# A change to a kernel

A Trainium2 kernel in raw Bass. Each change is traced through the code before it is run; then its result is given, and at the end why.

## The inputs

From the reference program:

~~~python
kernel_name = 'mk_audio_tower_d1_tok_audfeat768_r4_c40f69'
~~~

The reference program's inputs, by name, type and shape:

~~~text
x: float32 [64, 256, 192]
L0_tok_Wq: float32 [8, 16]
L0_tok_bq: float32 [8]
L0_tok_Wkv: float32 [16, 16]
L0_tok_bkv: float32 [8]
L0_attn_Wq: float32 [192, 768]
L0_attn_Wk: float32 [192, 192]
L0_attn_Wv: float32 [192, 192]
L0_attn_Wo: float32 [768, 192]
L0_ffn_in_weight: float32 [768, 192]
L0_ffn_in_bias: float32 [768]
L0_ffn_out_weight: float32 [768, 192]
~~~

## The kernel

This version passes the check below. Parts that the changes do not touch are left out, as marked.

~~~python
from contextlib import ExitStack
import numpy as np
import concourse.bass as bass
from concourse import mybir
ALU = mybir.AluOpType
ACT = mybir.ActivationFunctionType
F32 = mybir.dt.float32
F32R = mybir.dt.float32r
BF16 = mybir.dt.bfloat16
AX_X = mybir.AxisListType.X
P = 128
D = 192
D2 = D - P
DP = 2 * P
T = 16
T2 = T // 2
NH, NKV, HD = 12, 3, 64
REP = NH // NKV
DQ, DKV = NH * HD, NKV * HD
BANKW = 384
HALF = HD // 2
HID = 768
NM = HID // P
# ... lines 24 to 27 left out
SLOT = {h: h if h < 8 else (8, 9, 10, 11)[h - 8] for h in range(NH)}
# ... lines 29 to 47 left out
def program(nc, x, w_tok, b_tok, bq_row, w_att1, w_att2, wo, w_in1, w_in2, b_in, w_out,
            c_ident, c_rope_c, c_rope_s, c_rope_qc, c_rope_qs, c_mask, c_blk, out):
    NSEQ = x.shape[0]
    NP = NSEQ // 2
    with ExitStack() as ctx:
        def sb(name, shape, dt=F32):
            return ctx.enter_context(nc.sbuf_tensor(name, shape, dt))
        def sem(name):
            return ctx.enter_context(nc.semaphore(name))
        RING = [ctx.enter_context(nc.psum_tensor(f"ring{a}", [P, 1536], F32)) for a in range(2)]
        B6 = ctx.enter_context(nc.psum_tensor("bank6", [P, 512], F32))
        B7 = ctx.enter_context(nc.psum_tensor("bank7", [P, 512], F32))
# ... lines 60 to 66 stand in the diff
        bias_sc = sb("bias_sc", [P, 1])
        w_raw1, w_raw2 = sb("w_raw1", [P, 1152]), sb("w_raw2", [P, 1152])
        WH1, WL1, W2S = (sb(n, [P, 1152], F32R) for n in ("WH1", "WL1", "W2S"))
# ... lines 70 to 72 left out
        b_hid, wout_sb = sb("b_hid", [P, NM]), sb("wout_sb", [P, NM, D])
# ... lines 74 to 76 left out
        t_q = sb("t_q", [P, 2, D])
        t_s, t_e, t_a, t_aT = (sb(n, [P, 2, P]) for n in ("t_s", "t_e", "t_a", "t_aT"))
        t_neg, t_sum, t_rs = (sb(n, [P, 2]) for n in ("t_neg", "t_sum", "t_rs"))
        t_v, h_next, h_cur = (sb(n, [P, 2, D]) for n in ("t_v", "h_next", "h_cur"))
# ... lines 81 to 83 left out
        rot_c, rot_s = sb("rot_c", [P, 2, DQ + DKV]), sb("rot_s", [P, 2, DQ + DKV])
        q_tok, k_tok = sb("q_tok", [P, 2, DQ]), sb("k_tok", [P, 2, DP])
        qkT = sb("qkT", [P, 2, DQ + DP])
# ... lines 87 to 93 stand in the diff
        G, out_sb = sb("G", [P, NM, 2 * P]), sb("out_sb", [P, 2, D])
# ... lines 95 to 100 stand in the diff
        tqk_out, s_masked, s_max = (sem(n) for n in ("tqk_out", "s_masked", "s_max"))
        t_exp, t_rcp, t_norm = sem("t_exp"), sem("t_rcp"), sem("t_norm")
        aT_out, vq_out, h_out = sem("aT_out"), sem("vq_out"), sem("h_out")
        ln1_st, ln1_mv, ln1_ve, ln1_rs, xn_out = (
            sem(n) for n in ("ln1_st", "ln1_mv", "ln1_ve", "ln1_rs", "xn_out"))
        h_kept = sem("h_kept")
        xT_mm, XH_out, XL_out = sem("xT_mm"), sem("XH_out"), sem("XL_out")
        qkv_mm = sem("qkv_mm")
        rot_out = sem("rot_out")
        v_out, q_out = sem("v_out"), sem("q_out")
# ... lines 111 to 119 stand in the diff
        hid_mm = sem("hid_mm")
        gelu_out = sem("gelu_out")
        ffn_mm, res_out, stored = sem("ffn_mm"), sem("res_out"), sem("stored")
        x_dram = x.rearrange("s (i r) d -> s r i d", i=2)
        block = ctx.enter_context(nc.Block())
        def need(eng, s, value):
            if not isinstance(value, int) or value > 0:
                eng.wait_ge(s, value)
        def wait_apart(eng, passed, *waits):
            for s, v in waits:
                need(eng, s, v)
            eng.sem_inc(passed, 1)
# ... lines 132 to 140 left out
        def _(sp):
            for dst, src in ((wrep[:].rearrange("p j s -> p (j s)"), w_tok), (blk[:], c_blk), (bias_rows[:], b_tok),
                             (bqk_row[:, 0:P], bq_row)):
                sp.dma_start(dst, src).then_inc(s_w1, 16)
            def step(p, att, tok, ffn):
                if tok:
                    n = p + 1
                    need(sp, h_mm, n)
                    for a in range(2):
                        rows = x_dram[bass.ds(2 * n + a, 1)].rearrange("o r i d -> (o r) i d")
                        sp.dma_start(x_sb[:, :, a, :], rows).then_inc(x_loaded, 16)
                        sp.dma_start(x2_sb[:, :, a * D2:(a + 1) * D2], rows[:, :, P:D]).then_inc(x_loaded, 16)
                if ffn:
                    n = p - 1
                    sp.wait_ge(res_out, n + 1)
                    for k in range(2):
                        sp.dma_start(out[bass.ds(2 * n, 2), k * D2:(k + 1) * D2].rearrange("a r d -> r a d"),
                                     out_sb[(1 - k) * D2:(2 - k) * D2]).then_inc(stored, 16)
            step(-1, False, True, False)
            for dst, src in ((smask, c_mask), (ident, c_ident), (rope_c, c_rope_c), (rope_s, c_rope_s),
                             (rope_qc, c_rope_qc), (rope_qs, c_rope_qs)):
                sp.dma_start(dst[:], src).then_inc(s_const, 16)
# ... lines 163 to 168 left out
            sp.wait_ge(stored, 32 * NP)
        @block.scalar
        def _(act):
            act.wait_ge(x_loaded, 64)
            for dst, src in ((w_raw1, w_att1), (w_raw2, w_att2)):
                act.dma_start(dst[:], src).then_inc(s_w2, 16)
            for dst, src in ((win_raw[:, 0:HID], w_in1), (win_raw[:, HID:2 * HID], w_in2), (b_hid[:], b_in),
                             (wo_sb[:], wo.rearrange("(m r) d -> r m d", r=P)),
                             (wout_sb[:], w_out.rearrange("(m r) d -> r m d", r=P))):
                act.dma_start(dst, src).then_inc(s_w3, 16)
            act.wait_ge(s_w2, 16 * 2)
            nc.scalar.copy(WH1[:], w_raw1[:]).then_inc(s_hi, 1)
# ... lines 181 to 248 stand in the diff
                    if isinstance(p, int) and p == -1:
# ... lines 250 to 261 stand in the diff
                    wait_apart(pool, pool_passed, (ln2_mv, done))
                    nc.gpsimd.tensor_scalar(ve2[:, a:a + 1], mv2[:, a, 1:2], EPS, None, ALU.add).then_inc(ln2_ve, 1)
# ... lines 264 to 302 stand in the diff
                    pool.wait_ge(ln1_ve, n + 1)
# ... lines 304 to 309 stand in the diff
            dve.wait_ge(s_w1, 16 * 4)
            nc.vector.tensor_scalar(wrep[:, 0, :], wrep[:, 0, :], TOK_SCALE, None, ALU.mult).then_inc(s_scaled, 1)
            nc.vector.tensor_scalar(bias_sc[:], bias_rows[:, 0:1], TOK_SCALE, None, ALU.mult).then_inc(s_scaled, 1)
            nc.vector.tensor_scalar(bqk_row[:, 0:P], bqk_row[:, 0:P], TOK_SCALE, None, ALU.mult).then_inc(s_scaled, 1)
            nc.vector.memset(bqk_row[:, P:DP], 0.0).then_inc(s_scaled, 1)
            dve.wait_ge(s_scaled, 4)
            blk_v = blk[:].rearrange("p (b s) -> p b s", s=T2)
            for j, dst in ((0, bd_qk[:, 0:P // 2]), (1, bd_qk[:, P // 2:P]),
                           (2, bd_vqv[:, 0]), (0, bd_vqv[:, 1]), (2, bd_vqv[:, 2])):
                nc.vector.tensor_tensor(dst.rearrange("p (b s) -> p b s", s=T2), blk_v,
                                        wrep[:, j:j + 1, :].broadcast_to([P, 8, T2]), ALU.mult).then_inc(s_bd, 1)
            def attention_lo():
                dve.wait_ge(s_hi, 2)
                nc.vector.tensor_tensor(WL1[:], w_raw1[:], WH1[:].bitcast(F32), ALU.subtract).then_inc(s_lo, 1)
                nc.vector.tensor_tensor(W2S[D2:P, :], w_raw2[D2:P, :], W2S[D2:P, :].bitcast(F32),
                                        ALU.subtract).then_inc(s_lo, 1)
            def ffn_lo():
                dve.wait_ge(s_hi, 4)
                nc.vector.tensor_tensor(FL1[:], win_raw[:, 0:HID], FH1[:].bitcast(F32), ALU.subtract).then_inc(s_lo, 1)
                nc.vector.tensor_tensor(F2S[D2:P, :], win_raw[D2:P, HID:2 * HID], F2S[D2:P, :].bitcast(F32),
                                        ALU.subtract).then_inc(s_lo, 1)
            def stats(src, st, mv, a, s_st, s_mv, done):
                nc.vector.bn_stats(st[:, a, :], src[:, a, :]).then_inc(s_st, 1)
                wait_apart(dve, dve_passed, (s_st, done))
                nc.vector.bn_aggr(mv[:, a, :], st[:, a, :]).then_inc(s_mv, 1)
            def normalise(src, mean_var, rs, dst, a):
                nc.vector.tensor_scalar(dst[:, a, 0:D], src[:, a, :], mean_var[:, a, 0:1], rs[:, a:a + 1],
                                        ALU.subtract, ALU.mult)
                return nc.vector.tensor_scalar(dst[:, a, D:DP], src[:, a, P:D], mean_var[:, a, 0:1], rs[:, a:a + 1],
                                               ALU.subtract, ALU.mult)
            def step(p, att, tok, ffn):
                n = p + 1
                def rotate(a, banks):
                    if banks[0] == 0:
                        need(dve, q_out, 8 * (p - 1) + 4 * a + 4)
                    for b in banks:
                        heads = 6 if b < 2 else NKV
                        src = RING[a][:, 512 * b:512 * b + heads * HD]
                        c = slice(b * BANKW, b * BANKW + heads * HD)
                        dve.wait_ge(qkv_mm, 6 * p + 3 * a + b + 1)
                        cos_t, sin_t = (rope_qc, rope_qs) if b < 2 else (rope_c, rope_s)
                        cos = cos_t[:].rearrange("p (o d) -> p o d", o=1).broadcast_to([P, heads, HD])
                        sin = sin_t[:].rearrange("p (o t d) -> p o t d", o=1, t=2).broadcast_to([P, heads, 2, HALF])
                        nc.vector.tensor_tensor(rot_c[:, a, c].rearrange("p (h d) -> p h d", d=HD),
                                                src.rearrange("p (h d) -> p h d", d=HD), cos, ALU.mult)
                        nc.vector.tensor_tensor(rot_s[:, a, c].rearrange("p (h t d) -> p h t d", t=2, d=HALF),
                                                src.rearrange("p (h t d) -> p h t d", t=2, d=HALF)[:, :, ::-1, :],
                                                sin, ALU.mult).then_inc(rot_out, 1)
                def v_out_of_psum(a):
                    need(dve, pv_mm, 4 * (p - 1) + 2 * a + 2)
                    nc.vector.tensor_copy(v_tok[:, a], RING[a][:, 1024 + DKV:1024 + 2 * DKV]).then_inc(v_out, 1)
                def key_max(a):
                    for g in range(NKV):
                        dve.wait_ge(sc_mm, 6 * p + 3 * a + (2, 1, 3)[g])
                        nc.vector.tensor_reduce(
# ... lines 365 to 400 stand in the diff
                        dve.wait_ge(s_bd, 5)
# ... lines 402 to 411 stand in the diff
                    dve.wait_ge(s_mm, n + 1)
                    for a, bank in enumerate((B6, B7)):
                        nc.vector.tensor_tensor(t_s[:, a, :], bank[:, 2 * D:2 * D + P], smask[:],
                                                ALU.add).then_inc(s_masked, 1)
# ... lines 416 to 422 stand in the diff
                    dve.wait_ge(t_exp, 2 * n + 2)
                    nc.vector.reciprocal(t_rs[:], t_sum[:]).then_inc(t_rcp, 1)
                    dve.wait_ge(t_rcp, n + 1)
                    for a in range(2):
                        nc.vector.tensor_scalar(t_a[:, a, :], t_e[:, a, :], t_rs[:, a:a + 1], None,
# ... lines 428 to 433 stand in the diff
                    nc.vector.tensor_tensor(h_next[:], B6[:, 0:2 * D].rearrange("p (a d) -> p a d", a=2), t_q[:],
                                            ALU.add).then_inc(h_out, 1)
                    dve.wait_ge(h_out, n + 1)
                    for a in range(2):
                        nc.vector.bn_stats(st1[:, a, :], h_next[:, a, :]).then_inc(ln1_st, 1)
# ... lines 439 to 457 stand in the diff
                                            XH[:].rearrange("p a c -> p (a c)").bitcast(F32),
                                            ALU.subtract).then_inc(XL_out, 1)
                if att:
# ... lines 461 to 467 stand in the diff
            def group(out_ap, terms):
                for i, (lhsT, rhs) in enumerate(terms):
                    last = nc.tensor.matmul(out_ap, lhsT, rhs, start=(i == 0), stop=(i == len(terms) - 1))
                return last
# ... lines 472 to 478 stand in the diff
                    for b in banks:
                        c = slice(b * BANKW, (b + 1) * BANKW)
                        group(RING[a][:, 512 * b:512 * b + BANKW],
                              ((x1h, WH1[:, c]), (x1h, WL1[:, c]), (x1l, WH1[:, c]),
                               (x2h, W2S[:, c]), (x2l, W2S[:, c]))).then_inc(qkv_mm, 1)
                def qk_turned(a):
                    for t in range(8):
                        if t in (0, 3, 6):
                            pe.wait_ge(q_out, 8 * p + 4 * a + (1, 2, 4)[t // 3])
                        src = q_tok[:, a, t * P:(t + 1) * P] if t < 6 else k_tok[:, a, (t - 6) * P:(t - 5) * P]
                        last = nc.tensor.transpose(RING[a][:, t * P:(t + 1) * P], src, ident[:])
# ... lines 490 to 495 stand in the diff
                        last = nc.tensor.matmul(B6[:, a * D:(a + 1) * D], G[:, m, a * P:(a + 1) * P], wout_sb[:, m, :],
                                                start=(m == 0), stop=(m == NM - 1))
                    last.then_inc(ffn_mm, 1)
                def scores(a):
                    pe.wait_ge(qT_out, 4 * p + 2 * a + 2)
                    pe.wait_ge(v_out, 2 * p + a + 1)
                    for h in SCORE_ORDER:
                        t, half = divmod(HEADS.index(h), 2)
                        if h == 10:
                            pe.wait_ge(low_mm, 2 * p + a + 1)
                        rows, s, k0 = slice(half * HD, (half + 1) * HD), SLOT[h], DQ + (P if h >= 8 else 0)
                        last = nc.tensor.matmul(RING[a][:, s * P:(s + 1) * P], qkT[rows, a, t * P:(t + 1) * P],
                                                qkT[rows, a, k0:k0 + P], start=True, stop=True)
                        if h in BANK_ENDS:
# ... lines 510 to 523 stand in the diff
                            last = nc.tensor.matmul(RING[a][k * HD:(k + 1) * HD, 512 * b:512 * b + n_cols],
                                                    v_tok[:, a, g * HD:(g + 1) * HD], src, start=True, stop=True)
                        last.then_inc(pv_mm, 1)
                def ffn_first():
# ... lines 528 to 534 stand in the diff
                            c = slice(m * P, (m + 1) * P)
                            h1h, h2h = (HH[:, k].rearrange("p a t -> p (a t)") for k in range(2))
                            h1l, h2l = (HL[:, k].rearrange("p a t -> p (a t)") for k in range(2))
                            for i, (w, h) in enumerate(((FH1, h1h), (FL1, h1h), (F2S, h2h), (FH1, h1l), (F2S, h2l))):
                                if m == 0 and i == 3:
                                    pe.wait_ge(HL_out, p)
                                last = nc.tensor.matmul(bank[:, (m % 2) * DP:(m % 2 + 1) * DP], w[:, c], h,
                                                        start=(i == 0), stop=(i == 4))
                        last.then_inc(hid_mm, 1)
                qk_columns = (slice(1, 3), slice(0, 4, 3))
                def tok_qk_rest():
                    pe.wait_ge(x_loaded, 64 * (n + 1))
                    if isinstance(p, int) and p >= 0:
                        need(pe, XL_out, n)
                    for i in range(2):
# ... lines 550 to 556 stand in the diff
                            last = nc.tensor.matmul(dst, x_sb[:, i, a, 0:P], bd_qk[:], start=True, stop=True)
                    last.then_inc(qkT_mm, 1)
                def tok_v_scores():
                    pe.wait_ge(tqk_out, n + 1)
                    for i, bank in enumerate((B6, B7)):
                        nc.tensor.matmul(bank[:, 0:2 * D], bd_vqv[:, i:i + 2].rearrange("p b c -> p (b c)"),
                                         x_sb[:, i].rearrange("p a d -> p (a d)"), start=True, stop=True)
                    for a, bank in enumerate((B6, B7)):
                        own = slice(a * D2, (a + 1) * D2)
                        last = group(bank[:, 2 * D:2 * D + P], (
                            (qkT1[:, a, 0:P], qkT1[:, a, P:DP]), (qkT2[own, 0:P], qkT2[own, P:DP])))
# ... lines 568 to 573 stand in the diff
                        pe.wait_ge(t_norm, 2 * n + a + 1)
                        last = nc.tensor.transpose(B7[:, a * P:(a + 1) * P], t_a[:, a, :], ident[:])
                    last.then_inc(aT_mm, 1)
                def tok_h():
                    pe.wait_ge(aT_out, n + 1)
                    for a in range(2):
                        last = nc.tensor.matmul(B6[:, a * D:(a + 1) * D], t_aT[:, a, :], t_v[:, a, :],
                                                start=True, stop=True)
                    last.then_inc(h_mm, 1)
                def x_turned():
                    for a in range(2):
                        pe.wait_ge(xn_out, 2 * n + a + 1)
                        nc.tensor.transpose(B7[:, a * DP:a * DP + P], xn[:, a, 0:P], ident[:])
                        last = nc.tensor.transpose(B7[:, a * DP + P:(a + 1) * DP], xn[:, a, P:DP], ident[:])
# ... lines 588 to 605 stand in the diff
                if first == "tok":
                    pe.wait_ge(s_bd, 5)
                if first == "att":
                    pe.wait_ge(s_lo, 2)
                if first == "ffn":
                    pe.wait_ge(s_lo, 4)
                if att:
# ... lines 613 to 660 stand in the diff
    w_att = np.concatenate([Wq[:, order], Wk, Wv], axis=1)
    w_in = in_weight.T
# ... lines 663 to 691 left out
~~~

## The check

Each version is built for the chip and then run in the instruction-level simulator with its race detector on. The run must end, and the outputs must be finite and agree with the reference within bounds. A version can fail by a data race, a semaphore race, a deadlock, NaN or inf, wrong values, a read of memory that it has not written, or a refusal by the build. The simulator fills memory that was never written with NaN and refuses most reads of bytes that still belong to an earlier tile. The race detector takes semaphore waits and drains, with what follows from them, as order. Queue order serves between TensorE's matmuls and transposes, except in the row-tile case below; on another engine it does not order a compute instruction's write after an earlier compute instruction's read, whatever the distance. It also counts as data races, when nothing orders them, two engines on one PSUM bank and 32-partition quadrant, reads included; two matmuls from different row tiles of one tiling mode into one bank and quadrant; and two Pool instructions in which different Q7 cores both read or both write the same 16 partitions, the cores being counted from each operand's start partition. A wait on an engine's compute instruction covers its earlier compute instructions. Most reads of SBUF or PSUM bytes last written under another tensor's name are refused, padding included.

## Change 1, to the kernel above

~~~diff
--- before.py
+++ after.py
@@ -60,7 +60,7 @@
         ident, rope_c, rope_s = sb("ident", [P, P]), sb("rope_c", [P, HD]), sb("rope_s", [P, HD])
         rope_qc, rope_qs = sb("rope_qc", [P, HD]), sb("rope_qs", [P, HD])
         smask, blk = sb("smask", [P, P]), sb("blk", [P, P // 2])
-        half_neg, neg_one, warm = sb("half_neg", [P, 2]), sb("neg_one", [P, REP]), sb("warm", [P, 1])
+        half_neg, warm = sb("half_neg", [P, 2]), sb("warm", [P, 2])
         wrep = sb("wrep", [P, 3, T2])
         bd_qk, bd_vqv = sb("bd_qk", [P, P]), sb("bd_vqv", [P, 3, P // 2])
         bqk_row, bias_rows = sb("bqk_row", [P, DP]), sb("bias_rows", [P, 2])
@@ -87,7 +87,7 @@
         m_neg, e_sum, e_rcp = (sb(n, [P, 2, NH]) for n in ("m_neg", "e_sum", "e_rcp"))
         E, ET = sb("E", [P, 2, NH * P]), sb("ET", [P, 2, NH * P])
         v_tok, OT = sb("v_tok", [P, 2, DKV]), sb("OT", [P, 2, DQ])
-        h2 = sb("h2", [P, 2, D])
+        h2, h2_kept = sb("h2", [P, 2, D]), sb("h2_kept", [P, 2, D])
         st2, mv2, ve2, rs2 = sb("st2", [P, 2, 6]), sb("mv2", [P, 2, 2]), sb("ve2", [P, 2]), sb("rs2", [P, 2])
         hn = sb("hn", [P, 2, DP])
         HH, HL = sb("HH", [P, 2, 2, P], F32R), sb("HL", [P, 2, 2, P], F32R)
@@ -95,6 +95,7 @@
         s_const, s_w1, s_w2, s_w3 = sem("s_const"), sem("s_w1"), sem("s_w2"), sem("s_w3")
         s_scaled, s_bd, s_hi, s_lo, s_zero, s_warm = (
             sem(n) for n in ("s_scaled", "s_bd", "s_hi", "s_lo", "s_zero", "s_warm"))
+        s_warm_exp = sem("s_warm_exp")
         pool_passed, dve_passed = sem("pool_passed"), sem("dve_passed")
         x_loaded = sem("x_loaded")
         qkT_mm, s_mm, aT_mm, h_mm = (sem(n) for n in ("qkT_mm", "s_mm", "aT_mm", "h_mm"))
@@ -111,9 +112,9 @@
         qT_mm, qT_out = sem("qT_mm"), sem("qT_out")
         sc_mm, low_mm, max_out, exp_out = sem("sc_mm"), sem("low_mm"), sem("max_out"), sem("exp_out")
         rcp_out, prob_out = sem("rcp_out"), sem("prob_out")
-        ET_mm, ET_out = sem("ET_mm"), sem("ET_out")
+        ET_mm, ET_act, ET_dve = sem("ET_mm"), sem("ET_act"), sem("ET_dve")
         pv_mm, OT_out = sem("pv_mm"), sem("OT_out")
-        y_mm, h2_out = sem("y_mm"), sem("h2_out")
+        y_mm, h2_out, h2_copied = sem("y_mm"), sem("h2_out"), sem("h2_copied")
         ln2_st, ln2_mv, ln2_ve, ln2_rs, hn_out = (
             sem(n) for n in ("ln2_st", "ln2_mv", "ln2_ve", "ln2_rs", "hn_out"))
         hT_mm, HH_out, HL_out = sem("hT_mm"), sem("HH_out"), sem("HL_out")
@@ -181,68 +182,71 @@
             nc.scalar.copy(W2S[:], w_raw2[:]).then_inc(s_hi, 1)
             def step(p, att, tok, ffn):
                 n = p + 1
-                if ffn:
-                    act.wait_ge(hT_mm, p)
-                    nc.scalar.copy(HH[:].rearrange("p c a t -> p (c a t)"), B6[:]).then_inc(HH_out, 1)
                 def qk_turned(a):
                     for b in range(2):
                         c = slice(512 * b, 512 * (b + 1))
                         act.wait_ge(qT_mm, 4 * p + 2 * a + b + 1)
                         nc.scalar.copy(qkT[:, a, c], RING[a][:, c]).then_inc(qT_out, 1)
-                if ffn:
-                    act.wait_ge(s_warm, p)
-                    nc.scalar.activation(warm[:], warm[:], ACT.Gelu).then_inc(s_warm, 1)
-                if att:
-                    qk_turned(0)
-                if ffn:
-                    for m in range(NM):
-                        act.wait_ge(hid_mm, 3 * (p - 1) + m // 2 + 1)
-                        bank = (B7, B6, B7)[m // 2]
-                        nc.scalar.activation(G[:, m, :], bank[:, (m % 2) * DP:(m % 2 + 1) * DP], ACT.Gelu,
-                                             bias=b_hid[:, m:m + 1]).then_inc(gelu_out, 1)
-                if att:
-                    qk_turned(1)
                 def score_exp(a, g):
                     act.wait_ge(max_out, 6 * p + 3 * a + g + 1)
                     for s in range(REP * g, REP * (g + 1)):
                         last = nc.scalar.activation(E[:, a, s * P:(s + 1) * P], RING[a][:, s * P:(s + 1) * P], ACT.Exp,
                                                     bias=m_neg[:, a, s:s + 1], accum_out=e_sum[:, a, s:s + 1])
                     last.then_inc(exp_out, 1)
+                def late_probs_turned(g):
+                    act.wait_ge(ET_mm, 6 * p - 3 + g + 1)
+                    nc.scalar.copy(ET[:, 1, 512 * g:512 * (g + 1)],
+                                   RING[1][:, 512 * g:512 * (g + 1)]).then_inc(ET_act, 1)
+                def heads_out(a, q):
+                    for b, c in enumerate((slice(0, 512), slice(512, DQ))):
+                        act.wait_ge(pv_mm, 4 * q + 2 * a + b + 1)
+                        nc.scalar.copy(OT[:, a, c], RING[a][:, c]).then_inc(OT_out, 1)
+                def tok_vq(i, bank):
+                    act.wait_ge(s_masked, 2 * n + i + 1)
+                    for k, (dst, bias) in enumerate(((t_v, bias_rows[:, 1:2]), (t_q, bias_sc[:]))):
+                        r0 = (i ^ k) * (P // 2)
+                        rows = slice(r0, r0 + P // 2)
+                        nc.scalar.activation(dst[rows], bank[rows, 0:2 * D].rearrange("p (a d) -> p a d", a=2),
+                                             ACT.Identity, bias=bias[rows]).then_inc(vq_out, 1)
+                if ffn:
+                    late_probs_turned(0)
+                    late_probs_turned(2)
+                if att:
+                    qk_turned(0)
+                if ffn:
+                    heads_out(1, p - 1)
                 if att:
                     for g in range(NKV):
                         score_exp(0, g)
-                    score_exp(1, 0)
-                    score_exp(1, 1)
-                if tok:
+                if tok:
+                    if isinstance(p, int) and p == -1:
+                        act.wait_ge(s_scaled, 4)
+                    tok_vq(0, B6)
                     act.wait_ge(s_max, n + 1)
                     for a in range(2):
                         nc.scalar.activation(t_e[:, a, :], t_s[:, a, :], ACT.Exp, bias=t_neg[:, a:a + 1],
                                              accum_out=t_sum[:, a:a + 1]).then_inc(t_exp, 1)
-                    if isinstance(p, int) and p == -1:
-                        act.wait_ge(s_scaled, 4)
-                    for i, bank in enumerate((B6, B7)):
-                        act.wait_ge(s_masked, 2 * n + i + 1)
-                        for k, (dst, bias) in enumerate(((t_v, bias_rows[:, 1:2]), (t_q, bias_sc[:]))):
-                            r0 = (i ^ k) * (P // 2)
-                            rows = slice(r0, r0 + P // 2)
-                            nc.scalar.activation(dst[rows], bank[rows, 0:2 * D].rearrange("p (a d) -> p a d", a=2),
-                                                 ACT.Identity, bias=bias[rows]).then_inc(vq_out, 1)
-                if att:
-                    score_exp(1, 2)
+                    tok_vq(1, B7)
+                if ffn:
+                    act.wait_ge(hT_mm, p)
+                    nc.scalar.copy(HH[:].rearrange("p c a t -> p (c a t)"), B6[:]).then_inc(HH_out, 1)
+                    act.wait_ge(s_warm, p)
+                    nc.scalar.activation(warm[:, 0:1], warm[:, 0:1], ACT.Gelu).then_inc(s_warm, 1)
+                    for m in range(NM):
+                        act.wait_ge(hid_mm, 3 * (p - 1) + m // 2 + 1)
+                        bank = (B7, B6, B7)[m // 2]
+                        nc.scalar.activation(G[:, m, :], bank[:, (m % 2) * DP:(m % 2 + 1) * DP], ACT.Gelu,
+                                             bias=b_hid[:, m:m + 1]).then_inc(gelu_out, 1)
+                if att:
+                    heads_out(0, p)
                 if tok:
                     act.wait_ge(aT_mm, n + 1)
                     nc.scalar.copy(t_aT[:].rearrange("p a c -> p (a c)"), B7[:, 0:DP]).then_inc(aT_out, 1)
-                def heads_out(a):
-                    for b, c in enumerate((slice(0, 512), slice(512, DQ))):
-                        act.wait_ge(pv_mm, 4 * p + 2 * a + b + 1)
-                        nc.scalar.copy(OT[:, a, c], RING[a][:, c]).then_inc(OT_out, 1)
-                if att:
-                    for g in range(NKV):
-                        act.wait_ge(ET_mm, 6 * p + 3 + g + 1)
-                        nc.scalar.copy(ET[:, 1, 512 * g:512 * (g + 1)],
-                                       RING[1][:, 512 * g:512 * (g + 1)]).then_inc(ET_out, 1)
-                    heads_out(0)
-                    heads_out(1)
+                if att:
+                    qk_turned(1)
+                    act.wait_ge(s_warm_exp, p + 1)
+                    nc.scalar.activation(warm[:, 1:2], half_neg[:, 0:1], ACT.Exp).then_inc(s_warm_exp, 1)
+                    score_exp(1, 0)
                 if tok:
                     act.wait_ge(xT_mm, n + 1)
                     nc.scalar.copy(XH[:].rearrange("p a c -> p (a c)"), B7[:]).then_inc(XH_out, 1)
@@ -250,12 +254,15 @@
                         act.wait_ge(s_w3, 16 * 5)
                         nc.scalar.copy(FH1[:], win_raw[:, 0:HID]).then_inc(s_hi, 1)
                         nc.scalar.copy(F2S[:], win_raw[:, HID:2 * HID]).then_inc(s_hi, 1)
+                if att:
+                    score_exp(1, 1)
+                    score_exp(1, 2)
             run(act, step)
         @block.gpsimd
         def _(pool):
             nc.gpsimd.memset(half_neg[:], -0.5).then_inc(s_zero, 1)
-            nc.gpsimd.memset(warm[:], 0.0).then_inc(s_warm, 1)
-            nc.gpsimd.memset(neg_one[:], -1.0).then_inc(s_zero, 1)
+            nc.gpsimd.memset(warm[:, 0:1], 0.0).then_inc(s_warm, 1)
+            nc.gpsimd.memset(warm[:, 1:2], 0.0).then_inc(s_warm_exp, 1)
             def step(p, att, tok, ffn):
                 n = p + 1
                 def rstd2(done, a):
@@ -264,39 +271,44 @@
                     pool.wait_ge(ln2_ve, done)
                     nc.gpsimd.tensor_tensor(rs2[:, a:a + 1], ve2[:, a:a + 1], half_neg[:, 0:1],
                                             ALU.pow).then_inc(ln2_rs, 1)
+                def turned_in(a):
+                    need(pool, qT_mm, 4 * (p - 1) + 2 * a + 2)
+                    for b in range(3):
+                        pool.wait_ge(rot_out, 6 * p + 3 * a + b + 1)
+                        if b < 2:
+                            c = slice(b * BANKW, (b + 1) * BANKW)
+                            nc.gpsimd.tensor_tensor(q_tok[:, a, c], rot_c[:, a, c], rot_s[:, a, c],
+                                                    ALU.add).then_inc(q_out, 1)
+                        else:
+                            c = slice(DQ, DQ + 2 * HD)
+                            nc.gpsimd.tensor_tensor(k_tok[:, a, 0:2 * HD], rot_c[:, a, c], rot_s[:, a, c],
+                                                    ALU.add).then_inc(q_out, 1)
+                            c = slice(DQ + 2 * HD, DQ + DKV)
+                            kc, ks = (r[:, a, c].rearrange("p (o d) -> p o d", o=1).broadcast_to([P, 2, HD])
+                                      for r in (rot_c, rot_s))
+                            nc.gpsimd.tensor_tensor(k_tok[:, a, 2 * HD:].rearrange("p (o d) -> p o d", o=2),
+                                                    kc, ks, ALU.add).then_inc(q_out, 1)
+                def probs(a, g, q):
+                    pool.wait_ge(rcp_out, 6 * q + 3 * a + g + 1)
+                    e = E[:, a, 512 * g:512 * (g + 1)].rearrange("p (h k) -> p h k", h=REP)
+                    r = e_rcp[:, a, REP * g:REP * (g + 1)].rearrange("p (h o) -> p h o", o=1).broadcast_to([P, REP, P])
+                    nc.gpsimd.tensor_tensor(e, e, r, ALU.mult).then_inc(prob_out, 1)
+                if ffn:
+                    probs(1, 2, p - 1)
+                if att:
+                    turned_in(0)
                 if ffn:
                     rstd2(2 * p, 1)
                 if att:
-                    for a in range(2):
-                        need(pool, qT_mm, 4 * (p - 1) + 2 * a + 2)
-                        for b in range(3):
-                            pool.wait_ge(rot_out, 6 * p + 3 * a + b + 1)
-                            if b < 2:
-                                c = slice(b * BANKW, (b + 1) * BANKW)
-                                nc.gpsimd.tensor_tensor(q_tok[:, a, c], rot_c[:, a, c], rot_s[:, a, c],
-                                                        ALU.add).then_inc(q_out, 1)
-                            else:
-                                c = slice(DQ, DQ + 2 * HD)
-                                nc.gpsimd.tensor_tensor(k_tok[:, a, 0:2 * HD], rot_c[:, a, c], rot_s[:, a, c],
-                                                        ALU.add).then_inc(q_out, 1)
-                                c = slice(DQ + 2 * HD, DQ + DKV)
-                                kc, ks = (r[:, a, c].rearrange("p (o d) -> p o d", o=1).broadcast_to([P, 2, HD])
-                                          for r in (rot_c, rot_s))
-                                nc.gpsimd.tensor_tensor(k_tok[:, a, 2 * HD:].rearrange("p (o d) -> p o d", o=2),
-                                                        kc, ks, ALU.add).then_inc(q_out, 1)
                     wait_apart(pool, pool_passed, (h2_out, 2 * p))
                     nc.gpsimd.tensor_copy(h_cur[:], h_next[:]).then_inc(h_kept, 1)
-                    for a in range(2):
-                        for g in range(NKV):
-                            done, own = 6 * p + 3 * a + g + 1, slice(REP * g, REP * (g + 1))
-                            pool.wait_ge(exp_out, done)
-                            nc.gpsimd.tensor_tensor(e_rcp[:, a, own], e_sum[:, a, own], neg_one[:],
-                                                    ALU.pow).then_inc(rcp_out, 1)
-                            pool.wait_ge(rcp_out, done)
-                            probs = E[:, a, 512 * g:512 * (g + 1)].rearrange("p (h k) -> p h k", h=REP)
-                            nc.gpsimd.tensor_tensor(
-                                probs, probs, e_rcp[:, a, own].rearrange("p (h o) -> p h o", o=1)
-                                .broadcast_to([P, REP, P]), ALU.mult).then_inc(prob_out, 1)
+                if ffn:
+                    wait_apart(pool, pool_passed, (h2_out, 2 * p), (res_out, p - 1))
+                    nc.gpsimd.tensor_copy(h2_kept[:], h2[:]).then_inc(h2_copied, 1)
+                if att:
+                    for g in range(NKV):
+                        probs(0, g, p)
+                    turned_in(1)
                 if tok:
                     wait_apart(pool, pool_passed, (ln1_mv, 2 * n + 2))
                     nc.gpsimd.tensor_scalar(ve1[:], mv1[:, :, 1], EPS, None, ALU.add).then_inc(ln1_ve, 1)
@@ -304,6 +316,8 @@
                     nc.gpsimd.tensor_tensor(rs1[:], ve1[:], half_neg[:], ALU.pow).then_inc(ln1_rs, 1)
                 if att:
                     rstd2(2 * p + 1, 0)
+                    probs(1, 0, p)
+                    probs(1, 1, p)
             run(pool, step)
         @block.vector
         def _(dve):
@@ -365,36 +379,27 @@
                             m_neg[:, a, REP * g:REP * (g + 1)],
                             RING[a][:, 512 * g:512 * (g + 1)].rearrange("p (h k) -> p h k", k=P),
                             AX_X, ALU.max, negate=True).then_inc(max_out, 1)
-                def probs_turned(g):
-                    dve.wait_ge(ET_mm, 6 * p + g + 1)
-                    nc.vector.tensor_copy(ET[:, 0, 512 * g:512 * (g + 1)],
-                                          RING[0][:, 512 * g:512 * (g + 1)]).then_inc(ET_out, 1)
-                if ffn:
-                    dve.wait_ge(h2_out, 2 * p)
-                    stats(h2, st2, mv2, 1, ln2_st, ln2_mv, 2 * p)
-                if att:
-                    rotate(0, (0, 1))
-                if ffn:
-                    dve.wait_ge(ln2_rs, 2 * p)
-                    normalise(h2, mv2, rs2, hn, 1).then_inc(hn_out, 1)
-                if att:
-                    rotate(0, (2,))
+                def probs_turned(a, g, q):
+                    dve.wait_ge(ET_mm, 6 * q + 3 * a + g + 1)
+                    nc.vector.tensor_copy(ET[:, a, 512 * g:512 * (g + 1)],
+                                          RING[a][:, 512 * g:512 * (g + 1)]).then_inc(ET_dve, 1)
+                def sums_inverted(a, g, q):
+                    dve.wait_ge(exp_out, 6 * q + 3 * a + g + 1)
+                    own = slice(REP * g, REP * (g + 1))
+                    nc.vector.reciprocal(e_rcp[:, a, own], e_sum[:, a, own]).then_inc(rcp_out, 1)
+                def residual(a, done):
+                    dve.wait_ge(y_mm, done)
+                    nc.vector.tensor_tensor(h2[:, a, :], RING[a][:, 1024:1024 + D], h_cur[:, a, :],
+                                            ALU.add).then_inc(h2_out, 1)
+                    dve.wait_ge(h2_out, done)
+                    stats(h2, st2, mv2, a, ln2_st, ln2_mv, done)
+                if att:
+                    rotate(0, (0,))
+                if ffn:
+                    sums_inverted(1, 2, p - 1)
+                if att:
+                    rotate(0, (1, 2))
                     v_out_of_psum(0)
-                    rotate(1, (0,))
-                if ffn:
-                    dve.wait_ge(HH_out, p)
-                    nc.vector.tensor_tensor(HL[:].rearrange("p c a t -> p (c a t)"), B6[:],
-                                            HH[:].rearrange("p c a t -> p (c a t)").bitcast(F32),
-                                            ALU.subtract).then_inc(HL_out, 1)
-                if att:
-                    rotate(1, (1, 2))
-                    v_out_of_psum(1)
-                    key_max(0)
-                if ffn:
-                    dve.wait_ge(ffn_mm, 2 * p)
-                    need(dve, stored, 32 * (p - 1))
-                    nc.vector.tensor_tensor(out_sb[:], B6[:, 0:2 * D].rearrange("p (a d) -> p a d", a=2), h2[:],
-                                            ALU.add).then_inc(res_out, 1)
                 if tok:
                     dve.wait_ge(qkT_mm, n + 1)
                     if isinstance(p, int) and p == -1:
@@ -402,10 +407,20 @@
                     nc.vector.tensor_tensor(qkT1[:], B6[:].rearrange("p (a c) -> p a c", a=2),
                                             bqk_row[:].rearrange("p (o c) -> p o c", o=1).broadcast_to([P, 2, DP]), ALU.add)
                     nc.vector.tensor_tensor(qkT2[:], B7[:, 0:DP], bqk_row[:], ALU.add).then_inc(tqk_out, 1)
-                if att:
-                    key_max(1)
-                    probs_turned(0)
-                    probs_turned(1)
+                if ffn:
+                    probs_turned(1, 1, p - 1)
+                if att:
+                    key_max(0)
+                if ffn:
+                    residual(1, 2 * p)
+                if att:
+                    sums_inverted(0, 0, p)
+                    sums_inverted(0, 1, p)
+                if ffn:
+                    dve.wait_ge(ln2_rs, 2 * p)
+                    normalise(h2, mv2, rs2, hn, 1).then_inc(hn_out, 1)
+                if att:
+                    sums_inverted(0, 2, p)
                 if tok:
                     if isinstance(p, int) and p == -1:
                         dve.wait_ge(s_const, 16 * 6)
@@ -416,7 +431,15 @@
                     dve.wait_ge(s_masked, 2 * n + 2)
                     nc.vector.tensor_reduce(t_neg[:], t_s[:], AX_X, ALU.max, negate=True).then_inc(s_max, 1)
                 if att:
-                    probs_turned(2)
+                    rotate(1, (0, 1))
+                if ffn:
+                    dve.wait_ge(HH_out, p)
+                    nc.vector.tensor_tensor(HL[:].rearrange("p c a t -> p (c a t)"), B6[:],
+                                            HH[:].rearrange("p c a t -> p (c a t)").bitcast(F32),
+                                            ALU.subtract).then_inc(HL_out, 1)
+                if att:
+                    rotate(1, (2,))
+                    v_out_of_psum(1)
                 if tok:
                     if isinstance(p, int) and p == -1:
                         attention_lo()
@@ -428,6 +451,9 @@
                                                 ALU.mult).then_inc(t_norm, 1)
                 if isinstance(p, int) and p == 0:
                     ffn_lo()
+                if att:
+                    for g in range(NKV):
+                        probs_turned(0, g, p)
                 if tok:
                     dve.wait_ge(h_mm, n + 1)
                     need(dve, h_kept, n)
@@ -439,19 +465,17 @@
                     wait_apart(dve, dve_passed, (ln1_st, 2 * n + 2))
                     for a in range(2):
                         nc.vector.bn_aggr(mv1[:, a, :], st1[:, a, :]).then_inc(ln1_mv, 1)
+                if att:
+                    dve.wait_ge(h_kept, p + 1)
+                    need(dve, h2_copied, p)
+                    residual(0, 2 * p + 1)
+                if tok:
                     dve.wait_ge(ln1_rs, n + 1)
                     need(dve, xT_mm, n)
                     for a in range(2):
                         normalise(h_next, mv1, rs1, xn, a).then_inc(xn_out, 1)
-                def residual(a):
-                    dve.wait_ge(y_mm, 2 * p + a + 1)
-                    nc.vector.tensor_tensor(h2[:, a, :], RING[a][:, 1024:1024 + D], h_cur[:, a, :],
-                                            ALU.add).then_inc(h2_out, 1)
-                if att:
-                    dve.wait_ge(h_kept, p + 1)
-                    residual(0)
-                    dve.wait_ge(h2_out, 2 * p + 1)
-                    stats(h2, st2, mv2, 0, ln2_st, ln2_mv, 2 * p + 1)
+                if att:
+                    key_max(1)
                 if tok:
                     dve.wait_ge(XH_out, n + 1)
                     nc.vector.tensor_tensor(XL[:].rearrange("p a c -> p (a c)"), B7[:],
@@ -461,7 +485,15 @@
                     dve.wait_ge(ln2_rs, 2 * p + 1)
                     need(dve, hT_mm, p)
                     normalise(h2, mv2, rs2, hn, 0).then_inc(hn_out, 1)
-                    residual(1)
+                    sums_inverted(1, 0, p)
+                if ffn:
+                    dve.wait_ge(ffn_mm, 2 * p)
+                    need(dve, stored, 32 * (p - 1))
+                    dve.wait_ge(h2_copied, p)
+                    nc.vector.tensor_tensor(out_sb[:], B6[:, 0:2 * D].rearrange("p (a d) -> p a d", a=2), h2_kept[:],
+                                            ALU.add).then_inc(res_out, 1)
+                if att:
+                    sums_inverted(1, 1, p)
             run(dve, step)
         @block.tensor
         def _(pe):
@@ -472,7 +504,6 @@
             def step(p, att, tok, ffn):
                 n = p + 1
                 first = {-1: "tok", 0: "att", 1: "ffn"}.get(p) if isinstance(p, int) else None
-                toks_done = NP if isinstance(p, int) and p == NP else p + 1
                 def qkv(a, banks=range(3)):
                     need(pe, h2_out, 2 * (p - 1) + a + 1)
                     x1h, x2h, x1l, x2l = XH[:, a, 0:P], XH[:, a, P:DP], XL[:, a, 0:P], XL[:, a, P:DP]
@@ -490,6 +521,8 @@
                         if t % 4 == 3:
                             last.then_inc(qT_mm, 1)
                 def ffn_second(a):
+                    if tok and a == 0:
+                        pe.wait_ge(h_out, n + 1)
                     for m in range(NM):
                         if m in (0, 4):
                             pe.wait_ge(gelu_out, 6 * (p - 1) + (4 if m == 0 else 6))
@@ -510,14 +543,19 @@
                             last.then_inc(sc_mm, 1)
                         if h == 9:
                             last.then_inc(low_mm, 1)
-                def probs_turned(a, g):
-                    pe.wait_ge(prob_out, 6 * p + 3 * a + g + 1)
+                def probs_turned(a, g, q):
+                    pe.wait_ge(prob_out, 6 * q + 3 * a + g + 1)
                     for s in range(REP * g, REP * (g + 1)):
                         last = nc.tensor.transpose(RING[a][:, s * P:(s + 1) * P], E[:, a, s * P:(s + 1) * P], ident[:])
                     last.then_inc(ET_mm, 1)
-                def probs_v(a):
+                def probs_v(a, q):
                     for b, (cols, pair) in enumerate((((0, 512), (0, 1)), ((1024, 1280), (2, 2)))):
-                        pe.wait_ge(ET_out, 6 * p + 3 * a + 2 + b)
+                        if a == 0:
+                            pe.wait_ge(ET_dve, 4 * q + 2 + b)
+                        else:
+                            pe.wait_ge(ET_act, 2 * q + 1 + b)
+                            if b == 0:
+                                pe.wait_ge(ET_dve, 4 * q + 4)
                         n_cols = cols[1] - cols[0]
                         for k, g in enumerate(pair):
                             src = ET[:, a, cols[0] + k * n_cols:cols[1] + k * n_cols]
@@ -528,7 +566,10 @@
                     pe.wait_ge(HH_out, p)
                     for j, bank in enumerate((B7, B6, B7)):
                         if j == 0:
-                            pe.wait_ge(XL_out, toks_done)
+                            if tok:
+                                pe.wait_ge(vq_out, 4 * n + 4)
+                            else:
+                                pe.wait_ge(XL_out, NP)
                         if j == 2:
                             pe.wait_ge(gelu_out, 6 * (p - 1) + 2)
                         for m in (2 * j, 2 * j + 1):
@@ -550,7 +591,7 @@
                         dst = B7[:, 0:DP].rearrange("p (b c) -> p b c", b=4)[:, qk_columns[i]]
                         nc.tensor.matmul(dst, x2_sb[:, i], bd_qk[:], start=True, stop=True)
                 def tok_qk():
-                    need(pe, res_out, n - 1)
+                    need(pe, res_out, n - 2)
                     for i in range(2):
                         for a in range(2):
                             dst = B6[:, a * DP:(a + 1) * DP].rearrange("p (b c) -> p b c", b=4)[:, qk_columns[i]]
@@ -568,6 +609,8 @@
                     last.then_inc(s_mm, 1)
                 def tok_probs_turned():
                     pe.wait_ge(vq_out, 4 * n + 4)
+                    if ffn:
+                        pe.wait_ge(gelu_out, 6 * p)
                     if first == "tok":
                         pe.wait_ge(s_const, 16 * 6)
                     for a in range(2):
@@ -588,18 +631,21 @@
                     last.then_inc(xT_mm, 1)
                 def hn_turned():
                     pe.wait_ge(hn_out, 2 * p)
-                    pe.wait_ge(h_out, toks_done)
+                    if tok:
+                        pe.wait_ge(vq_out, 4 * n + 2)
+                    else:
+                        need(pe, res_out, p - 1)
                     for c in range(2):
                         for a in range(2):
                             last = nc.tensor.transpose(B6[:, (2 * c + a) * P:(2 * c + a + 1) * P],
                                                        hn[:, a, c * P:(c + 1) * P], ident[:])
                     last.then_inc(hT_mm, 1)
-                def output(a):
+                def output(a, q):
                     if first == "att":
                         pe.wait_ge(s_w3, 16 * 5)
                     for t in range(6):
                         if t % 4 == 0:
-                            pe.wait_ge(OT_out, 4 * p + 2 * a + t // 4 + 1)
+                            pe.wait_ge(OT_out, 4 * q + 2 * a + t // 4 + 1)
                         last = nc.tensor.matmul(RING[a][:, 1024:1024 + D], OT[:, a, t * P:(t + 1) * P], wo_sb[:, t, :],
                                                 start=(t == 0), stop=(t == 5))
                     last.then_inc(y_mm, 1)
@@ -613,48 +659,48 @@
                     pe.wait_ge(XH_out, p + 1)
                     pe.wait_ge(XL_out, p + 1)
                     qkv(0)
-                    qkv(1, (0, 1))
-                if ffn:
-                    hn_turned()
-                if att:
-                    qkv(1, (2,))
-                if att:
-                    qk_turned(0)
-                if ffn:
-                    ffn_first()
-                if att:
-                    qk_turned(1)
-                    scores(0)
-                if ffn:
-                    ffn_second(0)
-                    ffn_second(1)
                 if tok:
                     tok_qk_rest()
                     tok_qk()
-                if att:
+                if ffn:
+                    for g in range(NKV):
+                        probs_turned(1, g, p - 1)
+                if att:
+                    qk_turned(0)
+                if ffn:
+                    probs_v(1, p - 1)
+                if att:
+                    scores(0)
+                if ffn:
+                    output(1, p - 1)
+                if tok:
+                    tok_v_scores()
+                if att:
+                    qkv(1)
+                if ffn:
+                    hn_turned()
+                if att:
+                    for g in range(NKV):
+                        probs_turned(0, g, p)
+                if ffn:
+                    ffn_first()
+                if att:
+                    probs_v(0, p)
+                if tok:
+                    tok_probs_turned()
+                if att:
+                    qk_turned(1)
+                if tok:
+                    tok_h()
+                if att:
+                    output(0, p)
                     scores(1)
-                    probs_turned(0, 0)
-                    probs_turned(0, 1)
-                if tok:
-                    tok_v_scores()
-                if att:
-                    probs_turned(0, 2)
-                    probs_v(0)
-                if tok:
-                    tok_probs_turned()
-                if att:
-                    probs_turned(1, 0)
-                    probs_turned(1, 1)
-                if tok:
-                    tok_h()
-                if att:
-                    probs_turned(1, 2)
-                    output(0)
-                    probs_v(1)
+                if ffn:
+                    ffn_second(0)
                 if tok:
                     x_turned()
-                if att:
-                    output(1)
+                if ffn:
+                    ffn_second(1)
             run(pe, step)
 def laid_out(x, tok_Wq, tok_bq, tok_Wkv, tok_bkv, Wq, Wk, Wv, Wo, in_weight, in_bias, out_weight):
     order = [h * HD + d for h in HEADS for d in range(HD)]
~~~

### Trace

1. Hunks in order.
- `neg_one` goes, `warm` becomes [P, 2]; `h2_kept` [P, 2, D] is new.
- Semaphores: `s_warm_exp`, `h2_copied` new; `ET_out` split into `ET_act`, `ET_dve`.
- ACT: reordered. ET copies of a=1 (g=0,2) and `heads_out(1, p-1)` move into the next step; HH, Gelu moved after the tok Exp; an Exp warm-up on `warm[:, 1:2]`.
- Pool: `probs(1, 2, p-1)` carried over; reciprocals leave Pool; copy `h2` to `h2_kept`.
- DVE: reciprocals, ET copies, `residual(1, 2 * p)` one step later; the output add reads `h2_kept`.
- PE: `res_out` n-2, new B6/B7 waits, second half of attention one step later.

2. Warm-up. At p=0 ACT waits `s_warm_exp` 1, which only Pool's memset can supply. That memset follows the memset of `half_neg`, so a wait on it covers the read of `half_neg[:, 0:1]`. At p=1 the wait is for 2, ACT's own increment. Does dropping one `s_zero` increment starve a wait? No printed line waits on `s_zero`; the pow reading `half_neg` follows `pool.wait_ge(ln1_ve, n + 1)`, a later Pool instruction. Lines 132 to 140 are left out and give no ground for a finding.

3. Counters across the step boundary.
- `ET_mm`: step 0 gives 1..3 (a=0); step 1 gives 4..6 for (1,g,0), then 7..9 for (0,g,1). ACT waits `6 * p - 3 + g + 1`, at p=1 4 and 6; DVE for g=1 waits 0+3+1+1=5. Correct.
- `ET_dve`: q=0 gives 1,2,3 for a=0 and 4 at step 1. `probs_v(0,0)` waits 2, 3; `probs_v(1,0)` waits `ET_act` 1 and `ET_dve` 4, then `ET_act` 2. Each semaphore has one producer engine.
- `pv_mm`, `OT_out`, `y_mm`, `h2_out`, `prob_out`, `rcp_out`, `exp_out` all run a=0 of p, then a=1 of p. `residual(1, 2 * p)` at p=1 makes `h2_out` 2, `residual(0, 3)` follows. Correct.

4. Can the new order deadlock? Middle step p, p>=1.
PE `qkv(0)` needs XH/XL p+1 and `h2_out` 2p-1, all from step p-1. DVE rotates bank 0, then inverts (1,2) after `exp_out` 6p, ACT's last act in step p-1. Pool then does `probs(1,2,p-1)`, freeing PE's third turned transpose. DVE finishes rotate(0) and reads tok qk, which PE issued before those transposes. Pool's `turned_in(0)` feeds `qk_turned(0)`; ACT and DVE copy ET for a=1; PE does `probs_v(1)`, `scores(0)`; ACT `heads_out(1)`; PE `output(1)`; DVE `key_max(0)`, then `residual(1)`.
DVE waits `ln2_rs` 2p; Pool reaches `rstd2(2p,1)` straight after `turned_in(0)`. DVE's (0,0),(0,1) reciprocals need only ACT Exp, already reachable. No cycle.

5. Second half. PE `tok_v_scores`, `qkv(1)`, `hn_turned` (vq 4n+2 from ACT `tok_vq(0, B6)`, which needs only the B6 mask). ACT goes on to `s_max`, B7, HH. PE `probs_turned(0)` needs Pool `probs(0)`, placed before `turned_in(1)`. DVE rotates a=1 banks 0,1 and gives HL; PE `ffn_first` runs; ACT Gelu. DVE reaches the three a=0 ET copies after `t_exp`, which ACT posted before HH. `probs_v(0)` follows; ACT `heads_out(0)`, then t_aT; PE `tok_probs_turned` comes after `probs_v(0)`, so both are reachable. `tok_h` follows `qk_turned(1)`, and ACT does `aT_out` before it waits for `qT_mm`. `output(0)`, `scores(1)`, `ffn_second(0)`, `x_turned` each meet an already reachable producer. ACT `score_exp(1, 0)` needs DVE `key_max(1)`, after xn; xn needs `ln1_rs`, which Pool gives after `turned_in(1)`. No cycle.

6. PSUM B6 within a step. tok qk writes B6 after `need(pe, res_out, n - 2)`, i.e. p-1: is one output add still outstanding? Step p-1's add brings `res_out` to p-1, so n-2 is exact. Then V/scores after `tqk_out`; hn after `vq_out` 4n+2, itself after the B6 mask; HH then HL, ordered by `HH_out`; j=1 after `HL_out`; tok_h after `gelu_out` 6p; `ffn_second(0)` after `h_out` n+1. Without tok (NP-1, NP) hn waits `res_out` p-1, and at NP-1 the previous `ffn_second` had waited `h_out`. The Trainium skill's PSUM page makes any two engines on one bank and quadrant a collision, reads included; each handover here has a wait.

7. PSUM B7. tok qk after XL; V/scores after `tqk_out`; j=0 after `vq_out` 4n+4; j=2 after `gelu_out` 6(p-1)+2; tok transposes after `gelu_out` 6p; x_turned after `aT_out`; XL after `XH_out`. With no tok, `XL_out` NP replaces vq, and the previous `ffn_second` waited all Gelus.

8. RING. `probs_v(1)` writes bank 0 after ACT's g=0 copy, and bank 1 after DVE's g=1 copy (`ET_dve` 4q+4). `output(1)` writes bank 2 after ACT's g=2 copy. `qkv(1)` waits `h2_out` 2p, behind residual and OT reads. RING[0] is the same through `ET_dve` 4p+2, 4p+3, and `qkv(0)` through `h2_out` 2p-1. `scores(1)` waits `qT_out` 4p+4 and `v_out` 2p+2.

9. h2, h_cur, h2_kept. Does `residual(0, 2p+1)` overwrite h2[:,0] before the copy? `need(dve, h2_copied, p)` holds it. The next write of h2[:,1], at p+1, lies behind that same wait. The copy waits `(res_out, p - 1)`, so the earlier add has read h2_kept; the add waits `h2_copied` p. h_cur is replaced only after `h2_out` 2p. At p=0 that wait vanishes, but `turned_in(0)` waited on `rot_out`, later on DVE than h_next.
DVE's own reads of h2 in normalise: hn_out, hn_turned, hT_mm, HH_out p reach DVE before `residual(0)`, and HH_out p also precedes the next `residual(1)`.

10. Softmax buffers. e_sum of a=1 is rewritten after `max_out` from `key_max(1)`, which follows `sums_inverted(1,2,p-1)`. m_neg: DVE had waited the earlier `exp_out`. e_rcp: Pool's read led to `prob_out`, PE, scores, Exp, and back. E[:,1] was transposed before `scores(1)`. Reciprocal on DVE takes SBUF operands, legal, and equals the removed pow -1. v_tok of a=1 waits `pv_mm` 4p before its write.

11. Edges. p=NP: PE turns a=1, `probs_v(1)`, `output(1)`, hn, FFN; ACT, Pool and DVE have the matching pieces. Moved gates hold: `s_scaled` 4 precedes `tok_vq(0)` at p=-1, `s_w3` precedes `output(0, 0)` at p=0, and `ident` was awaited at p=-1. Space grows by about 1.5 KiB per partition.

12. No fault emerges. The riskiest access is the late add on `h2_kept` beside the rewritten h2, closed by `need(dve, h2_copied, p)` and `(res_out, p - 1)`; next is B6 with `n - 2`, closed in step 6. The forecast is a pass, the remaining doubt being a missed handover in a large reorder.

Verdict before the run: it passes the check (chance of passing: 85 in 100).

### Result

The version passed the check. It also gave the right result on a Trainium2 chip.

## Why change 1 passed

A near version failed with a data race:

~~~text
PsumBankConflict: PSUM bank conflict (core 0): PE WRITE(bank6) and the earlier DVE READ(bank6) both use PSUM bank 6, partitions 0-31, and nothing orders them: the earlier instruction is DVE instruction #122 and engine PE is only synchronized with DVE instructions through #121.
Prior Instruction I-994 : DVE TensorTensor wait:S[h_kept]>=2 out=[dt.float32@h_next_set:[[384, 128], [1, 384]]] in=[dt.float32@bank6_set:[[512, 128], [1, 384]], dt.float32@t_q_set:[[384, 128], [1, 384]]] op=AluOpType.add  update:S[h_out]++1
[cut]
~~~

From that version to this one:

~~~diff
--- before.py
+++ after.py
@@ -246,5 +246,5 @@
                     qk_turned(1)
                     act.wait_ge(s_warm_exp, p + 1)
-                    nc.scalar.activation(warm[:, 1:2], warm[:, 1:2], ACT.Exp).then_inc(s_warm_exp, 1)
+                    nc.scalar.activation(warm[:, 1:2], half_neg[:, 0:1], ACT.Exp).then_inc(s_warm_exp, 1)
                     score_exp(1, 0)
                 if tok:
@@ -522,4 +522,6 @@
                             last.then_inc(qT_mm, 1)
                 def ffn_second(a):
+                    if tok and a == 0:
+                        pe.wait_ge(h_out, n + 1)
                     for m in range(NM):
                         if m in (0, 4):
~~~

It most easily breaks on bank B6 between the token path and the second FFN matmul. DVE reads B6 in the add that forms `h_next` and increments `h_out`; PE then writes B6 in `ffn_second(0)`. The line that keeps this right is `pe.wait_ge(h_out, n + 1)` under `if tok and a == 0:`.

The near version lacks that wait. Its message names the DVE add reading bank6 (`h_kept` >= 2, so n = 2, p = 1) and a PE write to bank6, with PE synchronized only through DVE instruction #121, one short of #122, the add. The PE instruction is cut off; likely it is the first matmul of `ffn_second(0)`, the next PE writer of B6 after `tok_h`. The waits ahead of it, on `gelu_out`, `ET_dve`, `OT_out`, `qT_out` and `v_out` among others, do not follow from that add.

The deciding rule is in the message and on the skill's PSUM page: two engines on one bank and quadrant must be ordered, reads included.

The other differing line makes the Exp warm-up read `half_neg[:, 0:1]` instead of its own output; the message does not touch it.

Before the change, `hn_turned` waited `h_out` for `toks_done`, ahead of the FFN's writes to B6. The change moves the FFN's second half after `tok_h`, so the wait moved with it.

The trace in hindsight. Step 6 decided it: "`ffn_second(0)` after `h_out` n+1" is the very wait the near version lacks. Step 12 ranked B6 second, and for `n - 2` rather than for this wait.

Step 4 holds where it says "`exp_out` 6p, ACT's last act in step p-1": `score_exp(1, 2)` of step p-1 waits `max_out` 6p, is ACT's last work there, and brings `exp_out` to 6(p-1)+6 = 6p.

Step 2 left lines 132 to 140 open and rested nothing on them. The pass settles the doubt about a missed handover for the simulator, and the chip run gave the right result.

To carry over. When a reorder moves a PE write of a PSUM bank past another path's use of it, find the last other-engine read of that bank before the write's new place and check that a wait covers that read.
